# A change to a kernel

A Trainium2 kernel in raw Bass. Each change is traced through the code before it is run; then its result is given, and at the end why.

## The inputs

The reference program's inputs, by name, type and shape:

~~~text
x: float32 [2, 1024, 256]
ctx_1024: float32 [2, 64, 256]
L0_attn_W_in: float32 [256, 64]
L0_attn_b_in: float32 [64]
L0_attn_W_gate: float32 [256, 256]
L0_attn_b_gate: float32 [256]
L0_attn_W_out: float32 [256, 256]
L0_attn_b_out: float32 [256]
L0_attn_A: float32 [64, 64]
L0_attn_Bm: float32 [64, 64]
L0_attn_C: float32 [256, 64]
L0_attn_D: float32 [256, 64]
L0_xattn_Wq: float32 [256, 256]
L0_xattn_bq: float32 [256]
L0_xattn_Wk: float32 [256, 256]
L0_xattn_bk: float32 [256]
L0_xattn_Wv: float32 [256, 256]
L0_xattn_bv: float32 [256]
L0_xattn_Wo: float32 [256, 256]
L0_xattn_bo: float32 [256]
L0_ffn_Wr: float32 [256, 8]
L0_ffn_br: float32 [8]
L0_ffn_W_up: float32 [4, 256, 682]
L0_ffn_b_up: float32 [4, 682]
L0_ffn_W_down: float32 [8, 682, 256]
L0_ffn_b_down: float32 [8, 256]
~~~

## The kernel

This version passes the check below. Parts that the changes do not touch are left out, as marked.

~~~python
from contextlib import ExitStack
import concourse.bass as bass
from concourse import mybir
def decoder_block(
    nc, x, ctx, w_in, b_in, w_gate, b_gate, w_out, b_out, a_mat, b_mat, c_mat, d_mat,
    wq, bq, wk, bk, wv, bv, wo, bo, wr, br, w_up, b_up, w_down, b_down, out,
):
    F32, F32R, BF16 = mybir.dt.float32, mybir.dt.float32r, mybir.dt.bfloat16
    F16 = mybir.dt.float16
    I32, U32 = mybir.dt.int32, mybir.dt.uint32
    ALU, ACT, AX = mybir.AluOpType, mybir.ActivationFunctionType, mybir.AxisListType
    B, T, D = x.shape
    P = 128
    KC = D // P
    TOK = B * T
    L = 8
    CH = T // L
    NT = TOK // P
    NB = 4
    BLK = TOK // NB
    TPB = BLK // P
    NS = w_in.shape[1]
    SE = ctx.shape[1]
    DK = 16
    HD = D // DK
    PR = HD // 2
    E = wr.shape[1]
    TOP = TOK // E
    NG = w_up.shape[0]
    GS = E // NG
    F = w_up.shape[2]
    FC = -(-F // P)
    FP = FC * P
    FR = F - (FC - 1) * P
    assert 3 * FR + 2 == P
    RW = D + E
    EPS = 1e-5
    SCALE = DK ** -0.5
    ROUNDS = 15
    KQ = 3 * 32
    LAG = {"z1": -5, "mx": 2, "nmt": 6, "sc": 7, "pv": 11, "att": 12, "z2": 13, "x2t": 15, "lg": 16}
    LOW_BY_DVE = 5
    BY_POOL = 8
    UNITS = range(LAG["z1"], NT + LAG["lg"] + 1)
    LEVELS = [1 << k for k in range(7)]
    es = ExitStack()
    with es:
        def dram(name, shape):
            return nc.dram_tensor(name, shape, F32, kind="Internal").ap()
# ... lines 50 to 80 left out
        half_mask = place("half_mask", [P, 2], F32)
# ... lines 82 to 94 left out
        warm = place("warm", [P, 1], F32)
# ... lines 96 to 109 left out
        LGT = place("LGT", [P, P], F32)
# ... lines 111 to 117 left out
        X = place("X", [P, NT, RW], F32)
# ... lines 119 to 121 left out
        XH = place("XH", [P, NB, KC, BLK], F32R)
        XL = place("XL", [P, NB, KC, BLK], F32R)
        QH = place("QH", [P, 2, KC, BLK], F32R, offset_of["XH"])
        QL = place("QL", [P, 2, KC, BLK], F32R, offset_of["XL"])
        HU = place("HU", [P, TOK], F32)
        NMT = place("NMT", [P, 2, BLK], F32R, offset_of["HU"])
# ... lines 128 to 132 left out
        G = place("G", [P, NB, KC, BLK], F32)
        QS = place("QS", [P, 2, PR, BLK], F32R)
        PT0 = place("PT0", [P, PR, BLK], F32)
        PT = [PT0, PT1]
        WIN = [place(n, [P, KC, P], F32R) for n in ("WINH", "WINL")]
        WG = [place(n, [P, KC, D], F32R) for n in ("WGH", "WGL")]
        WOUT = place("WOUT", [P, KC, D], F32)
        WQ = place("WQ", [P, KC, D], F32)
        WO = [place(n, [P, KC, D], F32R) for n in ("WOH", "WOL")]
        W1 = place("W1", [P, D], F32)
        KS = place("KS", [P, PR, B, P], F32R)
        KM = place("KM", [P, B, KC, HD // KC, SE], F32R)
        VB = place("VB", [P, B, PR, 2, DK + 1], F32)
        ATT = place("ATT", [P, TPB, D], F32)
        ATH = place("ATH", [P, 2, KC, P], F32R)
        ATL = place("ATL", [P, 2, KC, P], F32R)
        PW = place("PW", [NS, L + 1, NS], F32, offset_of["ATT"])
        PB = place("PB", [NS, 6, NS], F32, end_of["PW"])
        TW = place("TW", [NS, 9, NS], F32)
        HS = place("HS", [NS, B, CH + 1], F32)
        NMF = place("NMF", [P, TPB, HD], F32)
        NMS = place("NMS", [P, 2, TPB, PR, 2, 2], F32R)
        REC = place("REC", [P, 2, HD], F32)
        SEL = place("SEL", [32, PR, P], F32R)
        stage = [offset_of["QS"]]
        def staged(name, shape, dt=F32):
            t = place(name, shape, dt, stage[0])
            stage[0] = end_of[name]
            assert stage[0] <= end_of["PT0"]
            return t
# ... lines 163 to 180 left out
        XG = place("XG", [P, NT, RW], F32)
        FTH = place("FTH", [P, 4, KC, TOP], F32R, offset_of["X"])
        FTL = place("FTL", [P, 4, KC, TOP], F32R, end_of["FTH"])
        MH = place("MH", [P, 4, FC, TOP], F32R)
        ML = place("ML", [P, 4, FC, TOP], F32R)
        OHH = place("OHH", [P, NT, 16, E], F16, offset_of["MH"])
        OHL = place("OHL", [P, NT, 16, E], F16, end_of["OHH"])
        OHT = place("OHT", [P, NT, 16, E], F16, end_of["OHL"])
        token_b = place("token_b", [P, NT, P], F16, end_of["OHT"])
        WUR = place("WUR", [P, 2, KC, FP], F32)
        WUH = place("WUH", [P, 2, KC, FP], F32R)
        WUL = place("WUL", [P, 2, KC, FP], F32R)
        WDR = place("WDR", [P, 2, FC, D], F32)
        WDH = place("WDH", [P, 3, FC, D], F32R)
        WDL = place("WDL", [P, 3, FC, D], F32R)
        OUT = place("OUT", [P, 4, D], F32)
        Y = place("Y", [P, NT, D], F32, offset_of["MH"])
# ... lines 198 to 204 left out
        ST = place("ST", [P, P], F32)
# ... lines 206 to 224 left out
        bank = [es.enter_context(nc.psum_tensor(f"bank{k}", [P, 512], F32)) for k in range(8)]
        digit_table = bank[7][:, 256:256 + 4 * ROUNDS].bitcast(I32)
        def sem(name):
            return es.enter_context(nc.semaphore(name))
        filled = [sem(f"filled{k}") for k in range(8)]
        moved = [sem(f"moved{k}") for k in range(8)]
        def live(g, stage):
            return 0 <= g - LAG[stage] < NT
        def batch_of(g, later):
            t = g - LAG["lg"] - later
            return t // TPB if 0 <= t < NT and t % TPB == TPB - 1 else None
        def block_of(g, stage):
            t = g - LAG.get(stage, 0)
            return t // TPB if 0 <= t < NT and t % TPB == 0 else None
# ... lines 239 to 246 left out
        def product(name, k):
            turn_of[name] = (k, uses[k])
            uses[k] += 1
        POWERS = [1 << k for k in range(9)]
        def xt_products(n):
            for c in range(KC):
                product(("xt", n, c), 6 * (n % 2) + c)
        xt_products(0)
        product("ab", 3)
        for n in range(NB):
            if n + 1 < NB:
                xt_products(n + 1)
            product(("u", n), 2 + n % 2)
            product(("pw", POWERS[n]), 4)
            product(("tw", POWERS[n]), 5)
        product("cd", 0)
        product("ctx", 1)
        product("w1", 3)
        STEP_GATES = {0: [(0, 0)], 6: [(0, 1)], 7: [(1, 0)]}
        CARRY_GATES = {4: [(1, 1)], 5: [(2, 0)], 6: [(2, 1)]}
        TABLES_AT = {19: (0, 1), 20: (3, 2), 21: (4,), 22: (5, 6), 23: (7, 8), 24: (9,)}
        GATE_UNITS = {-1: (4, 5), 2: (6,), 3: (7,)}
        GATE_BANKS = (2, 3, 2, 4, 2, 3, 4, 5)
        Y_BANKS = ((2, 3), (2, 3), (4, 5), (4, 5))
        Q_BANK = 1
        POWER_AT = {i: POWERS[3 + i] for i in range(1, 6)}
        for i in range(L):
            product(("step", i), 6 + i % 2)
            for q, half in STEP_GATES.get(i, ()):
                if half == 0:
                    product(("gate", q), GATE_BANKS[q])
            if i in POWER_AT:
                product(("pw", POWER_AT[i]), 4)
                if POWER_AT[i] < 256:
                    product(("tw", POWER_AT[i]), 5)
        KT_AT = {0: 0, 1: 1}
        V_AT = {2: 0, 3: 1}
        for k in range(len(LEVELS)):
            product(("carry", k), 6 + k % 2)
            for q, half in CARRY_GATES.get(k, ()):
                if half == 0:
                    product(("gate", q), GATE_BANKS[q])
            if k in KT_AT:
                product(("kt", KT_AT[k]), KT_AT[k])
            if k in V_AT:
                product(("v", V_AT[k]), 4 + V_AT[k])
        for q in range(4):
            product(("cor", q), 6 + q % 2)
        Y_UNIT = {2: 1, 3: 5}
        def y_products(n):
            for c in range(KC):
                product(("y", n, c), Y_BANKS[n][c])
        y_products(0)
        product(("gate", 3), GATE_BANKS[3])
        y_products(1)
        for g in UNITS:
            n = block_of(g, "x1t")
            if n is not None:
                for c in range(KC):
                    product(("x1t", n, c), c)
            if live(g, "z1"):
                product(("z1", g - LAG["z1"]), 6 + g % 2)
            for n in (2, 3):
                if g == Y_UNIT[n]:
                    y_products(n)
            for q in GATE_UNITS.get(g, ()):
                product(("gate", q), GATE_BANKS[q])
            for half in range(2):
                if live(g, "sc"):
                    t = g - LAG["sc"]
                    product(("sc", t // TPB, 2 * (t % TPB) + half), 4 + half)
                if half == 1 and batch_of(g, 0) is not None:
                    product(("lg", batch_of(g, 0)), 1)
                if half == 1 and batch_of(g, 1) is not None:
                    product(("lgt", batch_of(g, 1)), 1)
                if live(g, "mx"):
                    product(("mx", g - LAG["mx"], half), 2 + half)
                if half == 0 and block_of(g, "nmt") is not None:
                    product(("nmt", block_of(g, "nmt")), 0)
                if half == 0 and live(g, "pv"):
                    product(("pv", g - LAG["pv"]), 7)
            for c in range(KC):
                if block_of(g - c, "q") is not None:
                    product(("q", block_of(g - c, "q"), c), Q_BANK)
            if live(g, "att"):
                product(("att", g - LAG["att"]), 0)
            if live(g, "z2"):
                product(("z2", g - LAG["z2"]), 6)
            if live(g, "x2t"):
                product(("x2t", g - LAG["x2t"]), 1)
        product("st", 0)
# ... lines 338 to 344 left out
        FPAIRS = FC // 2
# ... lines 346 to 357 left out
        UP_BANKS = (0, 1, 2, 7)
        for step in expert_steps:
# ... lines 360 to 363 left out
            if step[0] == "dn":
                for h in range(2):
                    product(step + (h,), 3 + h)
        def bank_of(name):
            return bank[turn_of[name][0]]
        def wait_filled(eng, name):
            k, u = turn_of[name]
            eng.wait_ge(filled[k], u + 1)
        def wait_moved(eng, name):
            k, u = turn_of[name]
            eng.wait_ge(moved[k], u + 1)
        def wait_up_low(eng, g):
            eng.wait_ge(wu_lo_pool, min(g + 1, 2))
            if g >= 2:
                eng.wait_ge(wu_lo_dve, g - 1)
        def wait_down_low(eng, e):
            eng.wait_ge(*((wd_lo, e + 1) if e < LOW_BY_DVE else (wd_lo_dve, e + 1 - LOW_BY_DVE)))
        def phase2_over(eng):
            wait_moved(eng, ("lgt", NB - 1))
        def sem_filled(name):
            return filled[turn_of[name][0]]
        def sem_moved(name):
            return moved[turn_of[name][0]]
        x_in = [sem(f"x_in{n}") for n in range(NB)]
# ... lines 388 to 395 left out
        w_hi, w_lo = sem("w_hi"), sem("w_lo")
# ... lines 397 to 399 left out
        km_made = sem("km_made")
        kf_made, kh_made, kl_made, ks_in, sel_made, vb_made, vb_init = [
            sem(n) for n in ("kf_made", "kh_made", "kl_made", "ks_in", "sel_made", "vb_made", "vb_init")]
        KS_IN = 16 * 3 * (PR // KC)
# ... lines 404 to 411 left out
        low_digit, sel_in, qm_made, qm_in = \
# ... lines 413 to 431 left out
        def chain(eng, s):
            count = [0]
            def link(ins):
                count[0] += 1
                ins.then_inc(s, 1)
                eng.wait_ge(s, count[0])
            return link
        block = es.enter_context(nc.Block())
        def by_tiles(ap):
            return ap.rearrange("(b c j) d -> c b j d", b=B, c=CH)
# ... lines 442 to 509 left out
            def load_up(g):
                if g >= 2:
                    sp.wait_ge(wu_hi, g - 1)
                    wait_up_low(sp, g - 2)
                wu = w_up[g].rearrange("(c p) f -> p c f", p=P)
                sp.dma_start(WUR[:, g % 2, :, 0:F], wu).then_inc(wu_in[g % 2], 16)
                for k in range(2):
                    sp.dma_start(WUR[:, g % 2, :, F + k * FR:F + k * FR + FR], wu[:, :, F - FR:F])\
                        .then_inc(wu_in[g % 2], 16)
# ... lines 519 to 631 left out
            def scale(k, width=1, shifted=True):
                at = slice(k, k + width)
                pool.wait_ge(ln_var, k + width)
                link(pool.tensor_scalar(var_eps[:, at].unsqueeze(2), mean_var[:, at, 1:2], EPS, None, ALU.add))
                pool.tensor_tensor(rstd[:, at], var_eps[:, at], neg_half[:, 0:width], ALU.pow).then_inc(ln_pool, 1)
                scaled[0] += 1
                pool.wait_ge(ln_pool, scaled[0])
                if shifted:
                    pool.tensor_scalar(shift[:, k:k + 1], mean_var[:, k, 0:1], rstd[:, k:k + 1], -1.0,
                                       ALU.mult, ALU.mult).then_inc(ln_scale, 1)
# ... lines 642 to 661 left out
            def up_low(g):
                pool.wait_ge(wu_hi, g + 1)
                pool.tensor_tensor(WUL[:, g % 2], WUR[:, g % 2], WUH[:, g % 2].bitcast(F32), ALU.subtract)\
                    .then_inc(wu_lo_pool, 1)
            def down_low(e):
                pool.wait_ge(wd_hi, e + 1)
                if e >= 3:
                    wait_filled(pool, ("dn", e - 3, 1))
                last = WDR[:, e % 2, FC - 1]
                pool.tensor_scalar(last, last, stack_low[:, 1:2], None, ALU.mult).then_inc(wd_masked, 1)
                pool.tensor_tensor(WDL[:, e % 3, 0:FC - 1], WDR[:, e % 2, 0:FC - 1],
                                   WDH[:, e % 3, 0:FC - 1].bitcast(F32), ALU.subtract)
                pool.wait_ge(wd_masked, e + 1)
                pool.tensor_tensor(WDL[:, e % 3, FC - 1], last, WDH[:, e % 3, FC - 1].bitcast(F32), ALU.add)\
                    .then_inc(wd_lo, 1)
# ... lines 677 to 702 left out
        def _(act):
# ... lines 704 to 711 left out
            def whole(w, src, arrived):
                act.wait_ge(arrived, 16)
                act.activation(w[0][:], src[:], ACT.Copy).then_inc(w_hi, 1)
            whole(WIN, win_s, win_in)
            def x_high(n):
                for c in range(KC):
                    wait_filled(act, ("xt", n, c))
                    act.activation(XH[:, n, c], bank_of(("xt", n, c))[:], ACT.Copy).then_inc(xh_made, 1)
            x_high(0)
            for n in range(NB):
# ... lines 722 to 729 left out
                wait_filled(act, ("tw", m))
                act.activation(TW[:, n + 1, :], bank[5][0:NS, 0:NS], ACT.Copy).then_inc(moved[5], 1)
                if n == 1:
                    whole(WG, wg_s, wg_in)
            whole(WO, wo_s, wo_in)
            def gate_out(g):
                n, c = g // 2, g % 2
                wait_filled(act, ("gate", g))
                act.activation(G[:, n, c], bank_of(("gate", g))[:], ACT.Sigmoid,
                               bias=b_gate_c[:, c:c + 1]).then_inc(sem_moved(("gate", g)), 1)
            for i in range(L):
                if POWER_AT.get(i, 256) < 256:
                    m = POWER_AT[i]
                    wait_filled(act, ("tw", m))
                    act.activation(TW[:, 4 + i, :], bank[5][0:NS, 0:NS], ACT.Copy).then_inc(moved[5], 1)
                if i == 0:
                    act.wait_ge(bias1_in, 16 * 3)
                if i == 1:
                    wait_filled(act, "cd")
                    act.activation(cdt_s[:], bank[0][:, 0:D], ACT.Copy).then_inc(moved[0], 1)
                    wait_filled(act, "ctx")
                    for c in range(KC):
                        got = bank[1][:, c * P:(c + 1) * P].rearrange("p (b s) -> p b s", b=B)
                        last = act.activation(ctd_s[:, c], got.unsqueeze(2).to_broadcast([P, B, 2, SE]), ACT.Copy)
                    last.then_inc(moved[1], 1)
                if i == 4:
                    wait_filled(act, "w1")
                    act.activation(W1[:], bank[3][:, 0:D], ACT.Copy).then_inc(moved[3], 1)
                for q, half in STEP_GATES.get(i, ()):
                    if half == 1:
# ... lines 760 to 762 left out
            for k in range(len(LEVELS)):
# ... lines 764 to 766 left out
                if k in KT_AT:
                    c = KT_AT[k]
                    wait_filled(act, ("kt", c))
                    act.activation(kt_s[:, c], bank[c][:, 0:B * SE], ACT.Identity, bias=bk_c[:, c:c + 1])\
                        .then_inc(moved[c], 1)
                if k == 2:
                    wait_moved(act, ("kt", 0))
# ... lines 774 to 778 left out
                if k == 3:
                    act.wait_ge(kf_made, 2)
                    act.activation(kh_s[:], kf_s[:], ACT.Copy).then_inc(kh_made, 1)
            gate_out(3)
            def normalise(which, t):
                k = norm_at[which, t]
                act.wait_ge(*((ln_scale, t + 1) if which == 1 else (ln3_shift, t // 4 + 1)))
                r = Y[:, t, :] if which == 3 else X[:, t, 0:D]
                act.activation(r, r, ACT.Identity, bias=shift[:, k:k + 1], scale=rstd[:, k:k + 1])\
                    .then_inc(ln1_out if which == 1 else ln3_out, 1)
            def exps(m, j):
                if j == 0 and m == 0:
                    act.wait_ge(ks_in, KS_IN)
                    act.wait_ge(km_made, 4)
                if j == 0 and m == 1:
                    wait_filled(act, ("q", 0, KC - 1))
                    wait_filled(act, ("q", 1, KC - 1))
                if j == 0 and m >= 2:
                    wait_filled(act, ("pv", TPB * (m - 1) - 1))
                wait_filled(act, ("sc", m, j))
                act.activation(PT[m % 2][:, j, :], bank_of(("sc", m, j))[:], ACT.Exp, scale=SCALE)\
                    .then_inc(sem_moved(("sc", m, j)), 1)
            for g in UNITS:
                n = block_of(g, "x1t")
                if n is not None:
                    for c in range(KC):
                        wait_filled(act, ("x1t", n, c))
                        if n >= 2:
                            wait_filled(act, ("gate", 2 * n))
                            wait_filled(act, ("gate", 2 * n + 1))
                        act.activation(X1[n][:, c], bank[c][:], ACT.Copy).then_inc(moved[c], 1)
                if live(g - 1, "z1"):
                    normalise(1, g - 1 - LAG["z1"])
                for q in GATE_UNITS.get(g, ()):
                    gate_out(q)
                for half in range(2):
                    if live(g, "sc"):
                        t = g - LAG["sc"]
                        exps(t // TPB, 2 * (t % TPB) + half)
                    if half == 0 and block_of(g, "nmt") is not None:
                        n = block_of(g, "nmt")
                        wait_filled(act, ("nmt", n))
                        if n >= 2:
                            act.wait_ge(qm_in[n % 2], 16 * (n // 2))
                        if n == 0:
                            act.wait_ge(ks_in, KS_IN)
                            act.wait_ge(km_made, 4)
                            act.wait_ge(w_lo, 3)
                        elif n >= 2:
                            wait_filled(act, ("sc", n - 2, 1))
                        act.activation(QS[KQ:P, n % 2, 0, :], bank[0][0:32, :], ACT.Copy).then_inc(qm_made, 1)
                        act.activation(NMT[0:32, n % 2, :], bank[0][0:32, :], ACT.Copy).then_inc(moved[0], 1)
                        wait_moved(act, ("nmt", n))
                        act.activation(QS[KQ:P, n % 2, 1, :], NMT[0:32, n % 2, :].bitcast(F32), ACT.Copy)\
                            .then_inc(qm_made, 1)
                for c in range(KC):
                    n = block_of(g - c, "q")
                    if n is not None:
                        wait_filled(act, ("q", n, c))
                        if n >= 2:
                            wait_filled(act, ("mx", TPB * (n - 1) - 1, KC - 1))
                            act.wait_ge(qs_in[n % 2], 16 * 3 * 4 * (n // 2))
                        act.activation(QH[:, n % 2, c], bank_of(("q", n, c))[:], ACT.Identity,
                                       bias=bq_c[:, c:c + 1]).then_inc(q_hi, 1)
                if live(g, "att"):
                    t = g - LAG["att"]
                    wait_filled(act, ("att", t))
                    if t >= 2:
                        wait_filled(act, ("z2", t - 2))
                    act.activation(ATH[:, t % 2], bank_of(("att", t))[:, 0:D], ACT.Copy).then_inc(ath_made, 1)
                n = batch_of(g, 0)
                if n is not None:
                    wait_filled(act, ("lg", n))
                    if n:
                        wait_filled(act, ("lgt", n - 1))
                    act.activation(LGT[:], bank_of(("lg", n))[:, 0:P], ACT.Copy).then_inc(sem_moved(("lg", n)), 1)
                if live(g, "x2t"):
                    t = g - LAG["x2t"]
# ... lines 857 to 859 left out
                    act.activation(X2T[:, t % TPB, :], bank_of(("x2t", t))[:, 0:D], ACT.Copy)\
                        .then_inc(sem_moved(("x2t", t)), 1)
            act.wait_ge(lm_made, 1)
            act.activation(ex[:], lm[:], ACT.Exp).then_inc(ex_made, 1)
            act.activation(token_b[:], token_f[:].unsqueeze(2).to_broadcast([P, NT, P]), ACT.Copy).then_inc(step_made, 1)
            act.wait_ge(s2_made, 1)
            act.activation(X[:, :, D:RW], S2[:], ACT.Copy).then_inc(routed_made, 1)
            def down_high(e):
                act.wait_ge(wd_in[e % 2], 80 * (e // 2 + 1))
                if e >= 3:
                    wait_filled(act, ("dn", e - 3, 1))
                act.activation(WDH[:, e % 3, 0:FC - 1], WDR[:, e % 2, 0:FC - 1], ACT.Copy)
                act.activation(WDH[:, e % 3, FC - 1], WDR[:, e % 2, FC - 1], ACT.Identity,
                               bias=stack_one[:, 1:2], scale=stack_sign[:, 1:2]).then_inc(wd_hi, 1)
            def up_high(g):
                act.wait_ge(wu_in[g % 2], 48 * (g // 2 + 1))
                if g == 0:
                    act.wait_ge(wu_zero, 1)
                if g >= 2:
                    wait_filled(act, ("up", GS * (g - 1) - 1, FPAIRS - 1))
                act.activation(WUH[:, g % 2], WUR[:, g % 2], ACT.Copy).then_inc(wu_hi, 1)
            act.wait_ge(stack_masks, 1)
            up_high(0)
# ... lines 883 to 887 left out
            def middle_high(e, p):
# ... lines 889 to 900 left out
                if p < FPAIRS - 1:
                    act.activation(MH[:, e % 4, 2 * p:2 * p + 2], mid, ACT.Copy).then_inc(mh_made, 1)
                else:
                    act.activation(MH[:, e % 4, FC - 2], mid[:, 0], ACT.Copy)
# ... lines 905 to 924 left out
        def _(pe):
            order = [0] * 8
            def turn(name):
                k, u = turn_of[name]
                assert order[k] == u, name
                order[k] += 1
                if u:
                    pe.wait_ge(moved[k], u)
                return bank[k]
            def split_matmuls(o, pairs):
                last, n = None, 0
                for (ah, al), (bh, bl) in pairs:
                    for a, b in ((ah, bh), (ah, bl), (al, bh)):
                        last = pe.matmul(o, a, b, start=(n == 0), stop=(n == 3 * len(pairs) - 1))
                        n += 1
                return last
            def both(w, *at):
                return tuple(x[at] for x in w)
            def keep_busy(b, n):
                for _ in range(n):
                    pe.matmul(bank[b][:, :], ones_b[:], ones_b[:].unsqueeze(1).to_broadcast([P, 4, P]),
                              start=True, stop=True)
            ALLP = slice(None)
# ... lines 948 to 961 left out
            def x_transposed(n):
                pe.wait_ge(x_in[n], 16)
                for c in range(KC):
                    o = turn(("xt", n, c))
                    for s in range(TPB):
                        last = pe.transpose(o[:, s * P:(s + 1) * P], X[:, TPB * n + s, c * P:(c + 1) * P], ident[:])
                    last.then_inc(sem_filled(("xt", n, c)), 1)
# ... lines 969 to 988 left out
            def scan_constants():
                pe.wait_ge(cd_in, 32)
                o = turn("cd")
                for c in range(KC):
                    last = pe.transpose(o[:, c * P:(c + 1) * P], cd_s[:, c, :], ident[:])
                last.then_inc(filled[0], 1)
                pe.wait_ge(kv_in, 80)
                o = turn("ctx")
                for c in range(KC):
                    last = pe.transpose(o[:, c * P:(c + 1) * P], ctx_s[:, c * P:(c + 1) * P], ident[:])
                last.then_inc(filled[1], 1)
            def output_weight():
                o = turn("w1")
                wait_moved(pe, "cd")
                pe.wait_ge(mx_made, 1)
                pe.matmul(o[:, 0:D], mx_s[:], cdt_s[:], start=True, stop=True).then_inc(filled[3], 1)
# ... lines 1005 to 1008 left out
            def gate_half(g, half):
                n, m = g // 2, g % 2
                o = turn(("gate", g)) if half == 0 else bank_of(("gate", g))
                c = half
                for a, b in ((0, 0), (0, 1), (1, 0)):
                    last = pe.matmul(o[:, :], WG[a][:, c, m * P:(m + 1) * P], (XH, XL)[b][:, n, c],
                                     start=(half == 0 and (a, b) == (0, 0)), stop=(half == 1 and (a, b) == (1, 0)))
                if half == 1:
                    last.then_inc(sem_filled(("gate", g)), 1)
# ... lines 1018 to 1034 left out
            for k, d in enumerate(LEVELS):
# ... lines 1036 to 1046 left out
                if k in KT_AT:
# ... lines 1048 to 1050 left out
                    for c in range(KC):
                        last = pe.matmul(o[:, 0:B * SE], wk_s[:, c, m * P:(m + 1) * P], ctd_s[:, c, :, 0, :],
                                         start=(c == 0), stop=(c == KC - 1))
                    last.then_inc(filled[m], 1)
                if k in V_AT:
                    b = V_AT[k]
                    o = turn(("v", b))
                    for c in range(KC):
                        last = pe.matmul(o[:, 0:D], ctd_s[:, c, b].rearrange("p r s -> p (r s)"), wv_s[:, c, :],
                                         start=(c == 0), stop=(c == KC - 1))
                    last.then_inc(filled[4 + b], 1)
            wait_moved(pe, ("carry", len(LEVELS) - 1))
            for q in range(4):
                o = turn(("cor", q))
                for i in range(2 * q, 2 * q + 2):
                    if i:
                        last = pe.matmul(o[0:NS, (i % 2) * B * CH:(i % 2 + 1) * B * CH], PW[:, i, :], HS[:, :, 0:CH],
                                         start=True, stop=True)
                last.then_inc(sem_filled(("cor", q)), 1)
            wait_moved(pe, "w1")
            pe.wait_ge(w_lo, 3)
            pe.wait_ge(wout_in, 16)
            pe.wait_ge(wq_in, 16)
            def state_output(n):
                pe.wait_ge(h_start, 1)
                wait_moved(pe, ("cor", 2 * (n % 2)))
                wait_moved(pe, ("cor", 2 * (n % 2) + 1))
                for c in range(KC):
                    o = turn(("y", n, c))
                    pe.matmul(o[:, :], W1[:, c * P:(c + 1) * P], HU[:, n * BLK:(n + 1) * BLK], start=True, stop=True)\
                        .then_inc(sem_filled(("y", n, c)), 1)
            state_output(0)
            gate_half(3, 0)
            gate_half(3, 1)
            state_output(1)
            def mixer_out(t):
                n, s = t // TPB, t % TPB
                o = turn(("z1", t))
                for c in range(KC):
                    if s == 0:
                        wait_moved(pe, ("y", n, c))
                    last = pe.matmul(o[:, 0:D], G[:, n, c, s * P:(s + 1) * P], WOUT[:, c, :],
                                     start=(c == 0), stop=(c == KC - 1))
                last.then_inc(sem_filled(("z1", t)), 1)
            def transposed(n):
                pe.wait_ge(ln1_out, TPB * (n + 1))
                for c in range(KC):
                    o = turn(("x1t", n, c))
                    for s in range(TPB):
                        last = pe.transpose(o[:, s * P:(s + 1) * P], X[:, TPB * n + s, c * P:(c + 1) * P], ident[:])
                    last.then_inc(filled[c], 1)
            def queries(n, c):
                o = turn(("q", n, c))
                for k in range(KC):
                    wait_moved(pe, ("x1t", n, k))
                    last = pe.matmul(o[:, :], WQ[:, k, c * P:(c + 1) * P], X1[n][:, k],
                                     start=(k == 0), stop=(k == KC - 1))
                last.then_inc(sem_filled(("q", n, c)), 1)
            def high_scores(t, c):
                n, s = t // TPB, t % TPB
                if t == 0:
                    pe.wait_ge(km_made, 4)
                if s == 0:
                    pe.wait_ge(q_hi, KC * n + c + 1)
                o = turn(("mx", t, c))
                pe.matmul(o[:, :], QH[:, n % 2, c, s * P:(s + 1) * P],
                          KM[:, n // 2, c].rearrange("p h k -> p (h k)"), start=True, stop=True)\
                    .then_inc(sem_filled(("mx", t, c)), 1)
            def maxima_transposed(n):
                pe.wait_ge(nm_made, TPB * (n + 1))
                o = turn(("nmt", n))
                for s in range(TPB):
                    last = pe.transpose(o[0:32, s * P:(s + 1) * P],
                                        NMS[:, n % 2, s].rearrange("p j l h -> p (j l h)").bitcast(F32), ident[:])
                last.then_inc(filled[0], 1)
            def scores(m, j):
                r = m % 2
                if j == 0:
                    pe.wait_ge(ks_in, KS_IN)
                    pe.wait_ge(sel_in, 16 * B)
                    pe.wait_ge(qs_in[r], 16 * 3 * 4 * (m // 2 + 1))
                if j < 2:
                    pe.wait_ge(qm_made, 2 * m + j + 1)
                else:
                    pe.wait_ge(qm_in[r], 16 * (m // 2 + 1))
                o = turn(("sc", m, j))
                pe.matmul(o[:, :], KS[:, j, m // 2, :], QS[:, r, j, :], start=True, stop=True)\
                    .then_inc(sem_filled(("sc", m, j)), 1)
            def weighted(t, half):
                m, s = t // TPB, t % TPB
                o = turn(("pv", t)) if half == 0 else bank_of(("pv", t))
                if t == 0 and half == 0:
                    pe.wait_ge(vb_made, 2)
                    wait_moved(pe, ("v", 1))
                for j in range(4 * half, 4 * half + 4):
                    if s == 0:
                        wait_moved(pe, ("sc", m, j))
                    last = pe.matmul(o[:, j * 34:(j + 1) * 34], PT[m % 2][:, j, s * P:(s + 1) * P],
                                     VB[:, m // 2, j].rearrange("p h d -> p (h d)"), start=True, stop=True)
                if half == 1:
                    last.then_inc(sem_filled(("pv", t)), 1)
            def attention_transposed(t):
                wait_moved(pe, ("pv", t))
                o = turn(("att", t))
                for c in range(KC):
                    last = pe.transpose(o[:, c * P:(c + 1) * P], ATT[:, t % TPB, c * P:(c + 1) * P], ident[:])
                last.then_inc(sem_filled(("att", t)), 1)
            def attention_out(t):
                o = turn(("z2", t))
                wait_moved(pe, ("att", t))
                split_matmuls(o[:, 0:D], [
                    ((ATH[:, t % 2, c], ATL[:, t % 2, c]), both(WO, ALLP, c, ALLP)) for c in range(KC)
                ]).then_inc(sem_filled(("z2", t)), 1)
            def x2_transposed(t):
                pe.wait_ge(*((ln2_out, t + 1) if t < BY_POOL else (ln2_out_dve, t - BY_POOL + 1)))
                o = turn(("x2t", t))
                for c in range(KC):
                    last = pe.transpose(o[:, c * P:(c + 1) * P], X[:, t, c * P:(c + 1) * P], ident[:])
                last.then_inc(sem_filled(("x2t", t)), 1)
            def logits(n):
                if n == 0:
                    pe.wait_ge(bias2_in, 16 * (6 + NG))
                    pe.wait_ge(pool_consts, 1)
                o = turn(("lg", n))
                wait_moved(pe, ("x2t", TPB * n + TPB - 1))
                for c in range(KC):
                    for s in range(TPB):
                        last = pe.matmul(o[32 * s:32 * s + 32, 0:P], wr_s[:, c, :], X2T[:, s, c * P:(c + 1) * P],
                                         start=(c == 0), stop=(c == KC - 1))
                last.then_inc(sem_filled(("lg", n)), 1)
            def logits_transposed(n):
                o = turn(("lgt", n))
                wait_moved(pe, ("lg", n))
                pe.transpose(o[:, 0:P], LGT[:], ident[:]).then_inc(sem_filled(("lgt", n)), 1)
            for g in UNITS:
                if live(g, "z1"):
                    mixer_out(g - LAG["z1"])
                if block_of(g, "x1t") is not None:
                    transposed(block_of(g, "x1t"))
                for n in (2, 3):
                    if g == Y_UNIT[n]:
                        state_output(n)
                for q in GATE_UNITS.get(g, ()):
                    gate_half(q, 0)
                    gate_half(q, 1)
                for half in range(2):
                    if live(g, "sc"):
                        t = g - LAG["sc"]
                        scores(t // TPB, 2 * (t % TPB) + half)
                    if half == 1 and batch_of(g, 0) is not None:
                        logits(batch_of(g, 0))
                    if half == 1 and batch_of(g, 1) is not None:
                        logits_transposed(batch_of(g, 1))
                    if live(g, "mx"):
                        high_scores(g - LAG["mx"], half)
                    if half == 0 and block_of(g, "nmt") is not None:
                        maxima_transposed(block_of(g, "nmt"))
                    if live(g, "pv"):
                        weighted(g - LAG["pv"], half)
                for c in range(KC):
                    if block_of(g - c, "q") is not None:
                        queries(block_of(g - c, "q"), c)
                if live(g, "att"):
                    attention_transposed(g - LAG["att"])
                if live(g, "z2"):
                    attention_out(g - LAG["z2"])
                if live(g, "x2t"):
                    x2_transposed(g - LAG["x2t"])
            pe.wait_ge(s2_made, 1)
            o = turn("st")
            pe.transpose(o[:, 0:P], S2[:].rearrange("p t e -> p (t e)"), ident[:]).then_inc(filled[0], 1)
            pe.wait_ge(masks_made, 1)
            for r in range(ROUNDS):
                o = turn(("tot", r))
                pe.wait_ge(cnt_made, r + 1)
                pe.matmul(o[:, 0:3], same_expert[:], cnt[:, r, :], start=True, stop=True)\
                    .then_inc(sem_filled(("tot", r)), 1)
            pe.wait_ge(rt_made, 1)
            o = turn("thr")
            pe.matmul(o[:, 0:E], ones_f[:], rt[:], start=True, stop=True).then_inc(filled[3], 1)
            pe.wait_ge(prefix_in, 1)
            rows_g = cig[:, :, NT - 1:NT].to_broadcast([P, E, NT])
# ... lines 1233 to 1235 left out
            pe.matmul(o[:, 0:P], before_b[:], rows_g, start=True, stop=False)
            pe.matmul(o[:, 0:P], ident_b[:], flat(cxg), start=False, stop=True).then_inc(filled[4], 1)
            o = turn("pe")
            pe.matmul(o[:, 0:P], before_b[:], rows_e, start=True, stop=False)
# ... lines 1240 to 1242 left out
            pe.matmul(second, ones_b[:], first_rows.to_broadcast([P, E, NT // B]), start=False, stop=False)
            pe.matmul(o[:, 0:P], ones_b[:], rows_g, start=False, stop=True).then_inc(filled[5], 1)
            o = turn("ids")
            for t in range(NT):
                if t % (NT // 2) == 0:
                    pe.wait_ge(onehot_made, 2 * t // NT + 1)
                last = pe.matmul(o[:, 0:P], OHH[:, t].rearrange("p s e -> p (s e)"),
                                 OHT[:, t].rearrange("p s e -> p (s e)"), start=(t == 0), stop=(t == NT - 1))
            last.then_inc(filled[6], 1)
            pe.wait_ge(lh_made, 1)
            o = turn("idx")
            pe.matmul(o[:, 0:16], lh[:].rearrange("p a l -> p (a l)"), mask_16[:], start=True, stop=True)\
                .then_inc(filled[7], 1)
            def tokens(e):
                o = turn(("gt", e))
                pe.wait_ge(gathered[e], 32)
                for c in range(KC):
                    for h in range(2):
                        last = pe.transpose(o[:, (2 * c + h) * P:(2 * c + h + 1) * P],
                                            XG[:, 2 * e + h, c * P:(c + 1) * P], ident[:])
                last.then_inc(sem_filled(("gt", e)), 1)
            def up(e, p):
                g = e // GS
# ... lines 1266 to 1302 left out
            def low(w, src, n):
                dve.wait_ge(w_hi, n)
                dve.tensor_tensor(w[1][:], src[:], w[0][:].bitcast(F32), ALU.subtract).then_inc(w_lo, 1)
            low(WIN, win_s, 1)
            def x_low(n):
                for c in range(KC):
                    dve.wait_ge(xh_made, KC * n + c + 1)
                    dve.tensor_tensor(XL[:, n, c], bank_of(("xt", n, c))[:], XH[:, n, c].bitcast(F32), ALU.subtract)\
                        .then_inc(sem_moved(("xt", n, c)), 1)
            def head_rows():
                dve.wait_ge(pool_consts, 1)
                dve.tensor_scalar(pbits[:, 0:1], pidx[:], 4, 1, ALU.logical_shift_right, ALU.bitwise_and)
                dve.tensor_scalar(pbits[:, 1:2], pidx[:], 4, None, ALU.logical_shift_right)
                link(dve.tensor_copy(col_f[:], col_i[:]))
                link(dve.tensor_copy(pf[:, 0:2], pbits[:, 0:2]))
                dve.tensor_scalar(half_mask[:, 0:1], pf[:, 0:1], 0.0, None, ALU.is_equal)
                dve.tensor_scalar(half_mask[:, 1:2], pf[:, 0:1], 1.0, None, ALU.is_equal)
                dve.tensor_scalar(mask_hi3[:], col_f[:, 0:8], pf[:, 1:2], None, ALU.is_equal)\
                    .then_inc(head_masks, 1)
# ... lines 1322 to 1374 left out
            def between_steps(i):
                if i == 3:
                    low(WO, wo_s, 3)
# ... lines 1378 to 1417 left out
            def gated(n):
                for c in range(KC):
                    wait_filled(dve, ("y", n, c))
                    wait_moved(dve, ("gate", 2 * n + c))
                    dve.tensor_tensor(G[:, n, c], bank_of(("y", n, c))[:], G[:, n, c], ALU.mult)\
                        .then_inc(sem_moved(("y", n, c)), 1)
            gated(0)
            gated(1)
            def add(which, t, name):
                if t % TPB == 0:
                    dve.wait_ge(xb_added if which == 1 else bo_added, t // TPB + 1)
                wait_filled(dve, name)
                r = X[:, t, 0:D]
                dve.tensor_tensor(r, bank_of(name)[:, 0:D], r, ALU.add).then_inc(sem_moved(name), 1)
            def statistics(which, t, name):
                wait_moved(dve, name)
                k = norm_at[which, t]
                dve.bn_stats(bn6[:, k, :], X[:, t, 0:D]).then_inc(ln_stats, 1)
            def mean_variance(which, t):
                k = norm_at[which, t]
                dve.wait_ge(ln_stats, k + 1)
                dve.bn_aggr(mean_var[:, k, :], bn6[:, k, :]).then_inc(ln_var, 1)
            def maxima(t, c):
                name = ("mx", t, c)
                wait_filled(dve, name)
                half = HD // KC
                dve.tensor_reduce(NMF[:, t % 2, c * half:(c + 1) * half],
                                  bank_of(name)[:].rearrange("p (h k) -> p h k", k=SE), AX.X, ALU.max,
                                  negate=True).then_inc(sem_moved(name), 1)
            def by_pair(t):
                return NMF[:, t % 2, :].rearrange("p (j h) -> p j h", h=2)
            def maxima_high(t):
                for c in range(KC):
                    wait_moved(dve, ("mx", t, c))
                n, s = t // TPB, t % TPB
                if n >= 2 and s == 0:
                    wait_filled(dve, ("nmt", n - 2))
                dve.tensor_copy(NMS[:, n % 2, s, :, 0, :], by_pair(t)).then_inc(nm_hi, 1)
            def maxima_low(t):
                dve.wait_ge(nm_hi, t + 1)
                ns = NMS[:, t // TPB % 2, t % TPB]
                dve.tensor_tensor(ns[:, :, 1, :], by_pair(t), ns[:, :, 0, :].bitcast(F32), ALU.subtract)\
                    .then_inc(nm_made, 1)
            def weighted_sums(t):
                return bank_of(("pv", t))[:, 0:34 * PR].rearrange("p (h d) -> p h d", d=DK + 1)
            def inverse_sums(t):
                wait_filled(dve, ("pv", t))
                dve.reciprocal(REC[:, t % 2, :].unsqueeze(2), weighted_sums(t)[:, :, DK:DK + 1]).then_inc(rec_made, 1)
            def attended(t):
                dve.wait_ge(rec_made, t + 1)
                if t >= TPB:
                    wait_filled(dve, ("att", t - TPB))
                dve.tensor_tensor(ATT[:, t % TPB, :].rearrange("p (h d) -> p h d", d=DK), weighted_sums(t)[:, :, 0:DK],
                                  REC[:, t % 2, :].unsqueeze(2).to_broadcast([P, HD, DK]), ALU.mult)\
                    .then_inc(sem_moved(("pv", t)), 1)
# ... lines 1473 to 1588 left out
            def one_hot(out, k, b):
                at = slice(b * h, (b + 1) * h)
                return dve.tensor_tensor(out[:, at], sl_f[:, k, at, :].unsqueeze(2).to_broadcast([P, h, 16, E]),
                                         digit_b[:].unsqueeze(1).to_broadcast([P, h, 16, E]), ALU.is_equal)
# ... lines 1593 to 1612 left out
            def experts_out(e):
                for h in range(2):
                    s = 2 * e + h
                    wait_filled(dve, ("dn", e, h))
                    if e >= 2:
                        dve.wait_ge(scattered[e - 2], 32)
                    dve.tensor_scalar(OUT[:, s % 4, :], bank[3 + h][:, 0:D], XG[:, s, D + e:D + e + 1], None,
                                      ALU.mult).then_inc(moved[3 + h], 1)
# ... lines 1621 to 1633 left out
            def down_low(e):
                dve.wait_ge(wd_hi, e + 1)
                dve.tensor_tensor(WDL[:, e % 3, 0:FC - 1], WDR[:, e % 2, 0:FC - 1],
                                  WDH[:, e % 3, 0:FC - 1].bitcast(F32), ALU.subtract)
                dve.scalar_tensor_tensor(WDL[:, e % 3, FC - 1], WDR[:, e % 2, FC - 1], stack_low[:, 1:2],
                                         WDH[:, e % 3, FC - 1].bitcast(F32), ALU.mult, ALU.add)\
                    .then_inc(wd_lo_dve, 1)
# ... lines 1641 to 1673 left out
_INPUTS = ["x", "ctx_1024", "L0_attn_W_in", "L0_attn_b_in", "L0_attn_W_gate", "L0_attn_b_gate", "L0_attn_W_out",
# ... lines 1675 to 1677 left out
def kernel(**inputs):
# ... lines 1679 to 1683 left out
    for name in _INPUTS:
        a = np.ascontiguousarray(inputs[name])
        arrays[f"in_{name}"] = a
        args.append(nc.dram_tensor(f"in_{name}", a.shape, mybir.dt.from_np(a.dtype), kind="ExternalInput").ap())
    out = nc.dram_tensor("out", arrays["in_x"].shape, mybir.dt.float32, kind="ExternalOutput").ap()
# ... lines 1689 to 1691 left out
~~~

## The check

Each version is built for the chip and then run in the instruction-level simulator with its race detector on. The run must end, and the outputs must be finite and agree with the reference within bounds. A version can fail by a data race, a semaphore race, a deadlock, NaN or inf, wrong values, a read of memory that it has not written, or a refusal by the build. The simulator fills memory that was never written with NaN and refuses most reads of bytes that still belong to an earlier tile.

## Change 1, to the kernel above

~~~diff
--- before.py
+++ after.py
@@ -265,7 +265,7 @@
         STEP_GATES = {0: [(0, 0)], 6: [(0, 1)], 7: [(1, 0)]}
         CARRY_GATES = {4: [(1, 1)], 5: [(2, 0)], 6: [(2, 1)]}
         TABLES_AT = {19: (0, 1), 20: (3, 2), 21: (4,), 22: (5, 6), 23: (7, 8), 24: (9,)}
-        GATE_UNITS = {-1: (4, 5), 2: (6,), 3: (7,)}
+        GATE_UNITS = {-1: (4,), 0: (5,), 2: (6,), 4: (7,)}
         GATE_BANKS = (2, 3, 2, 4, 2, 3, 4, 5)
         Y_BANKS = ((2, 3), (2, 3), (4, 5), (4, 5))
         Q_BANK = 1
@@ -293,6 +293,8 @@
         for q in range(4):
             product(("cor", q), 6 + q % 2)
         Y_UNIT = {2: 1, 3: 5}
+        def early_maxima(g):
+            return block_of(g, "nmt") in (0, 1)
         def y_products(n):
             for c in range(KC):
                 product(("y", n, c), Y_BANKS[n][c])
@@ -311,6 +313,8 @@
                     y_products(n)
             for q in GATE_UNITS.get(g, ()):
                 product(("gate", q), GATE_BANKS[q])
+            if early_maxima(g):
+                product(("nmt", block_of(g, "nmt")), 0)
             for half in range(2):
                 if live(g, "sc"):
                     t = g - LAG["sc"]
@@ -321,8 +325,8 @@
                     product(("lgt", batch_of(g, 1)), 1)
                 if live(g, "mx"):
                     product(("mx", g - LAG["mx"], half), 2 + half)
-                if half == 0 and block_of(g, "nmt") is not None:
-                    product(("nmt", block_of(g, "nmt")), 0)
+                if half == 0 and block_of(g, "nmt") is not None and not early_maxima(g):
+                    product(("nmt", block_of(g, "nmt")), 1)
                 if half == 0 and live(g, "pv"):
                     product(("pv", g - LAG["pv"]), 7)
             for c in range(KC):
@@ -798,6 +802,21 @@
                 wait_filled(act, ("sc", m, j))
                 act.activation(PT[m % 2][:, j, :], bank_of(("sc", m, j))[:], ACT.Exp, scale=SCALE)\
                     .then_inc(sem_moved(("sc", m, j)), 1)
+            def maxima_rows(n):
+                wait_filled(act, ("nmt", n))
+                if n >= 2:
+                    act.wait_ge(qm_in[n % 2], 16 * (n // 2))
+                if n == 0:
+                    act.wait_ge(ks_in, KS_IN)
+                    act.wait_ge(km_made, 4)
+                    act.wait_ge(w_lo, 3)
+                elif n >= 2:
+                    wait_filled(act, ("sc", n - 2, 1))
+                act.activation(QS[KQ:P, n % 2, 0, :], bank_of(("nmt", n))[0:32, :], ACT.Copy).then_inc(qm_made, 1)
+                act.activation(NMT[0:32, n % 2, :], bank_of(("nmt", n))[0:32, :], ACT.Copy).then_inc(sem_moved(("nmt", n)), 1)
+                wait_moved(act, ("nmt", n))
+                act.activation(QS[KQ:P, n % 2, 1, :], NMT[0:32, n % 2, :].bitcast(F32), ACT.Copy)\
+                    .then_inc(qm_made, 1)
             for g in UNITS:
                 n = block_of(g, "x1t")
                 if n is not None:
@@ -811,26 +830,16 @@
                     normalise(1, g - 1 - LAG["z1"])
                 for q in GATE_UNITS.get(g, ()):
                     gate_out(q)
+                    if q == 2 * NB - 1:
+                        act.activation(warm[:], half_mask[:, 0:1], ACT.Exp)
+                if early_maxima(g):
+                    maxima_rows(block_of(g, "nmt"))
                 for half in range(2):
                     if live(g, "sc"):
                         t = g - LAG["sc"]
                         exps(t // TPB, 2 * (t % TPB) + half)
-                    if half == 0 and block_of(g, "nmt") is not None:
-                        n = block_of(g, "nmt")
-                        wait_filled(act, ("nmt", n))
-                        if n >= 2:
-                            act.wait_ge(qm_in[n % 2], 16 * (n // 2))
-                        if n == 0:
-                            act.wait_ge(ks_in, KS_IN)
-                            act.wait_ge(km_made, 4)
-                            act.wait_ge(w_lo, 3)
-                        elif n >= 2:
-                            wait_filled(act, ("sc", n - 2, 1))
-                        act.activation(QS[KQ:P, n % 2, 0, :], bank[0][0:32, :], ACT.Copy).then_inc(qm_made, 1)
-                        act.activation(NMT[0:32, n % 2, :], bank[0][0:32, :], ACT.Copy).then_inc(moved[0], 1)
-                        wait_moved(act, ("nmt", n))
-                        act.activation(QS[KQ:P, n % 2, 1, :], NMT[0:32, n % 2, :].bitcast(F32), ACT.Copy)\
-                            .then_inc(qm_made, 1)
+                    if half == 0 and block_of(g, "nmt") is not None and not early_maxima(g):
+                        maxima_rows(block_of(g, "nmt"))
                 for c in range(KC):
                     n = block_of(g - c, "q")
                     if n is not None:
@@ -1122,7 +1131,7 @@
                 for s in range(TPB):
                     last = pe.transpose(o[0:32, s * P:(s + 1) * P],
                                         NMS[:, n % 2, s].rearrange("p j l h -> p (j l h)").bitcast(F32), ident[:])
-                last.then_inc(filled[0], 1)
+                last.then_inc(sem_filled(("nmt", n)), 1)
             def scores(m, j):
                 r = m % 2
                 if j == 0:
@@ -1193,6 +1202,8 @@
                 for q in GATE_UNITS.get(g, ()):
                     gate_half(q, 0)
                     gate_half(q, 1)
+                if early_maxima(g):
+                    maxima_transposed(block_of(g, "nmt"))
                 for half in range(2):
                     if live(g, "sc"):
                         t = g - LAG["sc"]
@@ -1203,7 +1214,7 @@
                         logits_transposed(batch_of(g, 1))
                     if live(g, "mx"):
                         high_scores(g - LAG["mx"], half)
-                    if half == 0 and block_of(g, "nmt") is not None:
+                    if half == 0 and block_of(g, "nmt") is not None and not early_maxima(g):
                         maxima_transposed(block_of(g, "nmt"))
                     if live(g, "pv"):
                         weighted(g - LAG["pv"], half)
~~~

### Trace

1. The hunks in order.
- `GATE_UNITS`: gate 5 moves from unit -1 to 0 and gate 7 from 3 to 4 (banks 3 and 5).
- `early_maxima(g)` is true for "nmt" blocks 0 and 1.
- Product list: early "nmt" goes before the half loop on bank 0; the other blocks keep their place but take bank 1.
- ACT: `maxima_rows(n)` gathers the old body, with `bank_of` and `sem_moved` for `bank[0]` and `moved[0]`. It is called early for n < 2. An added `Exp` writes `warm` from `half_mask` after gate 7.
- PE: `maxima_transposed` increments `sem_filled(("nmt", n))` and is called at the matching places.

2. Sizes. A [P, BLK] fp32 product fills one bank, so BLK is taken as 512. Then TPB = 4, NT = 16, KC = 2, and UNITS is -5..32. "nmt" (lag 6) falls at g = 6, 10, 14, 18. `None in (0, 1)` is false, so other units are untouched.

3. Does PE issue in product order, as `assert order[k] == u` demands? For g = 6 and 10 both lists put "nmt" after the gates and before the halves. For g = 14 and 18 both keep it after "mx" and before "pv" in half 0. Gates use the same dictionary in both. The assert holds.

4. Bank 0 by hand: x1t at 0 and 4, nmt 0 at 6, x1t at 8, nmt 1 at 10, x1t at 12, then "att" from 12. Each `turn` waits on the previous use's `moved[0]`. ACT makes it with `.then_inc(moved[c], 1)` for x1t and in `maxima_rows` for nmt. Every use on bank 0 here still has one fill and one move.

5. Bank 1: x1t 3 and q(3, 0) at 12, q(3, 1) at 13, nmt 2 at 14, x2t 0 at 15, x2t 1 at 16, x2t 2 at 17, nmt 3 at 18, x2t 3 at 18, "lg" from 19. The nmt 3 turn waits for x2t 2's move. ACT makes that at the end of unit 17, before its unit 18 code, and all it waits for there was issued by PE earlier. The transpose writes `o[0:32]` across the 512 columns, and ACT reads those rows of the same `bank_of`.

6. Can `moved[1]` be met by the wrong increment? nmt 2 is filled only after PE has passed the turn wait for q(3, 1), and ACT moves it only after `wait_filled`. Increments from different producers on this semaphore are therefore chained through PE. No mixed count arises.

7. Could the nmt 2 turn at g = 14 hang? It now needs q(3, 1) moved, where bank 1 was next needed only at g = 15. ACT's part, `q_hi`, is in unit 13 and waits on mx(7, 1) and on `qs_in` from block 1, both earlier. The bank release for "q" is in the omitted vector code. A hang would need that code to wait first on something PE issues after nmt 2 in unit 14, such as mx(12, 1). No printed line shows such a wait; this remains open.

8. Could the early nmt hang? Block 0 needs `nm_made` 4, from mx tiles 0..3, issued in units 2..5. Block 1 needs 8, from tiles 4..7, issued in units 6..9. All inputs on PE precede the early call. `maxima_low(7)` needs only `nm_hi`, which needs the two moves of tile 7. The functions themselves need no mx(8, 0), though their calling order is left out.

9. ACT at g = 10 now runs `maxima_rows(1)` before `exps(0, 6)`. PE issues nmt 1 before scores(0, 6) too, so the orders agree. The write to `QS[KQ:P, 1]` is read by PE only for m = 1, at g = 11 onward, after `qm_made` 3. For n = 0 the waits `KS_IN`, `km_made` 4 and `w_lo` 3 are all kept; for n >= 2 so are `qm_in` and `("sc", n - 2, 1)`. No wait was lost with the removed block.

10. `NMT` lies over the first two blocks of `HU`. Those are read by `state_output(0)` and `(1)` before the unit loop, on PE. MATMULs complete in program order by the Trainium skill's TensorE page, and nmt's fill comes later on that engine. The overwrite is ordered.

11. Gates. Bank 3: y1, gate 5 at 0, mx from 2. Bank 5: y2 at 1, gate 7 at 4, y3 at 5, sc at 7. Each later turn needs `gate_out`, which ACT runs in the gate's own unit. `gated(3)` needs y3 from unit 5 anyway, and gate 7's fill at 4 precedes it.

12. Does delaying gate 7 behind `normalise(1, 8)` make a cycle? y3 at unit 5 follows z1(10), which reuses bank 7 after z1(8) at g = 3, so DVE must already have done add(8). Gate 7 additionally needs tile 8's statistics and the pool scale. DVE's place for them relative to `gated(3)` is left out. Nothing printed makes tile 8 depend on gate 7: it uses `G[:, 2]` and y2.

13. Do the later gates read overwritten `XH`/`XL`? They read blocks 2 and 3. `QH` and `QL` cover blocks 0 and 1. `X1[n]` for n >= 2 waits on gates 2n and 2n+1 at g = 8 and 12. `X1[1]` is written at g = 4, before gate 7, with no gate wait. Its placement is left out, but `exps` with m = 1 waits for q(0, 1) and q(1, 1) before writing `PT1`, which suggests that X1's first blocks share space with `PT1` rather than block 3.

14. The added Exp. `half_mask` is written by DVE in `head_rows`, ahead of `head_masks`. At g = 4 ACT has just passed `ln_scale` 9, which pool raises after DVE's `ln_var` 9. DVE is strict FIFO by the Trainium skill's PSUM page, so if `head_rows` is called before the unit loop the read is ordered through that chain. The call is not printed. The operands are [P, 1] fp32 in SBUF, legal for ScalarE; 0 or 1 gives a finite exp. No printed line reads `warm` afterwards, so its value affects nothing shown.

15. Weighing. Printed producers, consumers, bank turns and waits all agree, and no certain fault was found. The riskiest new access is nmt 2 on bank 1 at g = 14; `if u: pe.wait_ge(moved[k], u)` closes its hazard, leaving a cycle through omitted vector order as the residual doubt. The forecast is a pass, with deadlock the next likeliest result.

Verdict before the run: it passes the check (chance of passing: 77 in 100).

### Result

The version passed the check. It also gave the right result on a Trainium2 chip.

## Why change 1 passed

A near version deadlocked:

~~~text
DeadlockException: Deadlock detected!
simulate(): machine quiescent with 23 timeline(s) still parked — deadlock:
  core 0 I-1145: parked on SemWait { wait: SyncWait { sync_type: semaphore, id: 101, ant_name: Some("filled1"), wait_mode: sem_ge_imm, wait_value: Some(17), wait_reg: None }, receive_overhead_ns: 4 }
  core 0 I-2183: parked on SemWait { wait: SyncWait { sync_type: semaphore, id: 171, ant_name: Some("qm_made"), wait_mode: sem_ge_imm, wait_value: Some(5), wait_reg: None }, receive_overhead_ns: 12 }
[cut]
~~~

From that version to this one:

~~~diff
--- before.py
+++ after.py
@@ -1132,5 +1132,5 @@
                     last = pe.transpose(o[0:32, s * P:(s + 1) * P],
                                         NMS[:, n % 2, s].rearrange("p j l h -> p (j l h)").bitcast(F32), ident[:])
-                last.then_inc(filled[0], 1)
+                last.then_inc(sem_filled(("nmt", n)), 1)
             def scores(m, j):
                 r = m % 2
~~~

The place that could most easily have broken is the block 2 "nmt" handshake. `product(("nmt", block_of(g, "nmt")), 1)` moves blocks 2 and 3 to bank 1, and `wait_filled(act, ("nmt", n))` takes its semaphore from that table. The PE increment must follow, and `last.then_inc(sem_filled(("nmt", n)), 1)` makes it do so.

The near version kept `last.then_inc(filled[0], 1)`. Counting the printed bank 1 products before block 2: xt for blocks 0 and 2, ctx, kt 1, then x1t and two q products for each of four blocks, which is 4 + 12 = 16. So ACT waits for `filled1` to reach 17, the value in the message, while the increment goes to `filled[0]`. The other printed wait, `qm_made` at 5, is PE's `2 * m + j + 1` for m = 2, j = 0. ACT raises that only after the missing fill. PE stops there, before the next bank 1 product, so nothing else supplies the count. The printed message gives no engine or operation for I-1145 and I-2183, so the pairing is likely, though both values fit.

In the kernel before the change every "nmt" was on bank 0, so the literal `filled[0]` was right.

The deciding rule comes from the code: producer and waiter must use the semaphore of the same bank.

The trace in hindsight. Steps 4 to 6 decided it: fills and moves on banks 0 and 1 stay paired. They rely on the increment that step 1 records as `sem_filled(("nmt", n))`, but no step tests it against ACT's wait. Step 15 names the right access, nmt 2 on bank 1, yet credits `if u: pe.wait_ge(moved[k], u)`, which guards reuse of the bank; the fill increment is what the near run shows to matter. 

Steps 7, 8, 12, 13 and 14 rest partly on left-out vector order, placement, `norm_at` or the `head_rows` call; the `PT1` sharing in step 13 is a guess. The pass shows no deadlock from step 7's doubt in the simulator, and the chip gave the right result.

To carry over. When a product is moved to another PSUM bank, check that the increment of its producer, the wait and increment of its consumer, and both bank operands all follow the new bank, looking for any literal bank index left behind.
